# A change to a kernel

A Trainium2 kernel in Tile for eight cores. Each change is traced through the code before it is run; then its result is given, and at the end why.

## The inputs

From the reference program:

~~~python
kernel_name = 'mk_seq_preln_d1_jaxref_r8_8da034'
_drawn_inputs = setup_float32
def setup_float32(seed: int=0):
    np.random.seed(seed)
    _w = jnp.asarray
    def _L0_attn_setup():
        import jax, jax.numpy as jnp
        import numpy as np
        import math
        NUM_HEADS = 8
        EMB = 128
        HEAD_DIM = 128
        B, T = (1, 512)
        def sinusoidal_pe(T, d, dtype=jnp.float32):
            pos = jnp.arange(T, dtype=dtype)[:, None]
            inv_freq = jnp.exp(-math.log(10000.0) * jnp.arange(0, d, 2, dtype=dtype) / d)
            ang = pos * inv_freq[None, :]
            pe = jnp.zeros((T, d), dtype=dtype)
            pe = pe.at[:, 0::2].set(jnp.sin(ang))
            pe = pe.at[:, 1::2].set(jnp.cos(ang))
            return pe
        key = jax.random.key(0)
        ks = jax.random.split(key, 6)
        s = lambda fan_in: 1.0 / math.sqrt(fan_in)
        x = jax.random.normal(ks[0], (B, T, EMB), dtype=jnp.float32)
        Wq = jax.random.normal(ks[1], (EMB, NUM_HEADS * HEAD_DIM), dtype=jnp.float32) * s(EMB)
        bq = jax.random.normal(ks[2], (NUM_HEADS * HEAD_DIM,), dtype=jnp.float32) * s(EMB)
        Wkv = jax.random.normal(ks[3], (EMB, 2 * HEAD_DIM), dtype=jnp.float32) * s(EMB)
        bkv = jax.random.normal(ks[4], (2 * HEAD_DIM,), dtype=jnp.float32) * s(EMB)
        Wo = jax.random.normal(ks[5], (NUM_HEADS * HEAD_DIM, EMB), dtype=jnp.float32) * s(NUM_HEADS * HEAD_DIM)
        return {'x': x, 'Wq': Wq, 'bq': bq, 'Wkv': Wkv, 'bkv': bkv, 'Wo': Wo}
    _L0_attn_in = _L0_attn_setup()
    def _L0_ffn_setup():
        import jax, jax.numpy as jnp
        import numpy as np
        NUM_EXPERTS_TOTAL = 9
        TOP_K = 2
        key = jax.random.key(0)
        k0, k1, k2, k3, k4 = jax.random.split(key, 5)
        B, S, H, I = (2, 256, 128, 352)
        E = NUM_EXPERTS_TOTAL
        x = jax.random.normal(k0, (B, S, H), dtype=jnp.float32)
        Wr = jax.random.normal(k1, (H, E), dtype=jnp.float32) * 0.02
        Wg = jax.random.normal(k2, (E, H, I), dtype=jnp.float32) * 0.02
        Wu = jax.random.normal(k3, (E, H, I), dtype=jnp.float32) * 0.02
        Wd = jax.random.normal(k4, (E, I, H), dtype=jnp.float32) * 0.02
        return {'x': x, 'Wr': Wr, 'Wg': Wg, 'Wu': Wu, 'Wd': Wd}
    _L0_ffn_in = _L0_ffn_setup()
    _d = {'L0_attn_x': _L0_attn_in['x'], 'L0_attn_Wq': _L0_attn_in['Wq'], 'L0_attn_bq': _L0_attn_in['bq'], 'L0_attn_Wkv': _L0_attn_in['Wkv'], 'L0_attn_bkv': _L0_attn_in['bkv'], 'L0_attn_Wo': _L0_attn_in['Wo'], 'L0_ffn_Wr': _L0_ffn_in['Wr'], 'L0_ffn_Wg': _L0_ffn_in['Wg'], 'L0_ffn_Wu': _L0_ffn_in['Wu'], 'L0_ffn_Wd': _L0_ffn_in['Wd']}
    _x0 = _d['L0_attn_x']
    _d['L0_attn_x'] = jax.random.normal(jax.random.fold_in(jax.random.key(0), 1), (8, 512, 128), dtype=_x0.dtype)
    del _x0
    return _d
def setup_float32(seed=0):
    import zlib
    import numpy as np
    out = dict(_drawn_inputs(seed))
    spreads = {}
    factors = {'L0_attn_bq': 2.984,
     'L0_ffn_Wr': 8.0,
     'L0_ffn_Wg': 8.0,
     'L0_ffn_Wu': 8.0,
     'L0_ffn_Wd': 8.0}
    for name, (base, spread) in spreads.items():
        noise = np.random.default_rng([zlib.crc32(name.encode()), seed]).standard_normal(out[name].shape)
        drawn = base * np.exp(spread * noise) if base else spread * noise
        out[name] = jnp.asarray(drawn.astype(out[name].dtype))
    for name, factor in factors.items():
        out[name] = (out[name] * factor).astype(out[name].dtype)
    return out
def setup_inputs():
    return {k: jnp.asarray(v).astype(jnp.bfloat16) for k, v in setup_float32(0).items()}
~~~

## The kernel

This version passes the check below.

~~~python
import math
from contextlib import ExitStack
import numpy as np
import concourse.bass as bass
from concourse import mybir
F32 = mybir.dt.float32
BF = mybir.dt.bfloat16
FH = mybir.dt.float16
ACT = mybir.ActivationFunctionType
ALU = mybir.AluOpType
AX = mybir.AxisListType
T, E, H, NE, I = 512, 128, 8, 9, 352
NT = T // 128
SCALE = 1.0 / math.sqrt(128)
SHIFT = 6.0
ORDER = [3, 2, 1, 0]
LAG = 4
NWARM = 14
def input_shard_spec():
    return {"L0_attn_x": (("core_a", "core_b", "hbm"), None, None)}
def _pe_table():
    pos = np.arange(T, dtype=np.float64)[:, None]
    f = np.exp(-math.log(10000.0) * np.arange(0, E, 2, dtype=np.float64) / E)
    pe = np.zeros((T, E), np.float64)
    pe[:, 0::2] = np.sin(pos * f)
    pe[:, 1::2] = np.cos(pos * f)
    return np.ascontiguousarray(pe.T).astype(np.float16)
class Flow:
    def __init__(self):
        self.t = 0.0
        self.due = []
    def flush(self, upto):
        while self.due and self.due[0][0] <= upto:
            _, stages = self.due.pop(0)
            self.run(stages)
    def run(self, stages):
        cost, fn = stages[0][1:3]
        fn()
        self.t += cost
        if len(stages) > 1:
            self.side(stages[1:])
    def side(self, stages):
        self.due.append((self.t + stages[0][0], stages))
        self.due.sort(key=lambda d: d[0])
    def main(self, cost, fn):
        self.flush(self.t)
        fn()
        self.t += cost
def kernel(tc, ins, outs):
    nc = tc.nc
    x, out = ins["L0_attn_x"], outs[0]
    Wq, bq, Wkv, bkv, Wo = (ins["L0_attn_" + n] for n in ("Wq", "bq", "Wkv", "bkv", "Wo"))
    Wr, Wg, Wu, Wd = (ins["L0_ffn_" + n] for n in ("Wr", "Wg", "Wu", "Wd"))
    ident_d = nc.inline_tensor(np.eye(128, dtype=np.float16), "ident")
    pe_d = nc.inline_tensor(_pe_table(), "pet")
    sel = np.zeros((128, NE, 128), np.float16)
    for e in range(NE):
        sel[e, e, :] = 1
    sel_d = nc.inline_tensor(sel, "sel")
    with ExitStack() as st:
        cp = st.enter_context(tc.sbuf_pool(name="const", bufs=1))
        sp = st.enter_context(tc.sbuf_pool(name="small", bufs=4))
        wp = st.enter_context(tc.sbuf_pool(name="work", bufs=4))
        nc.scalar.preload_act_table_set("exp_and_others")
        xt = cp.tile([128, NT, E], BF, name="xt")
        xr = x[0].rearrange("(t p) e -> p t e", p=128)
        nc.sync.dma_start(out=xt[:, 0:2], in_=xr[:, 0:2])
        nc.scalar.dma_start(out=xt[:, 2:4], in_=xr[:, 2:4])
        ident = cp.tile([128, 128], FH, name="identt")
        nc.sync.dma_start(out=ident[:], in_=ident_d[:, :])
        wkv = cp.tile([128, 256], BF, name="wkv")
        nc.scalar.dma_start(out=wkv[:], in_=Wkv[:, :])
        wq = cp.tile([128, 1024], BF, name="wq")
        nc.sync.dma_start(out=wq[:], in_=Wq[:, :])
        brow = cp.tile([10, 128], BF, name="brow")
        nc.scalar.dma_start(out=brow[0:8, :], in_=bq.rearrange("(h d) -> h d", d=128))
        nc.sync.dma_start(out=brow[8:10, :], in_=bkv.rearrange("(h d) -> h d", d=128))
        pet = cp.tile([128, T], FH, name="pett")
        nc.scalar.dma_start(out=pet[:], in_=pe_d[:, :])
        wo = cp.tile([128, H, E], BF, name="wo")
        nc.sync.dma_start(out=wo[:], in_=Wo.rearrange("(h d) e -> d h e", d=128))
        wr = cp.tile([128, NE], BF, name="wr")
        nc.sync.dma_start(out=wr[:], in_=Wr[:, :])
        selt = cp.tile([128, NE, 128], FH, name="selt")
        nc.sync.dma_start(out=selt[:], in_=sel_d[:, :, :])
        wg = cp.tile([128, NE, 384], BF, name="wg")
        wu = cp.tile([128, NE, 384], BF, name="wu")
        wd = cp.tile([128, NE, 3, E], BF, name="wd")
        for e0 in range(0, NE, 3):
            nc.sync.dma_start(out=wg[:, e0:e0 + 3, 0:I], in_=Wg[e0:e0 + 3].rearrange("e h i -> h e i"))
            nc.sync.dma_start(out=wu[:, e0:e0 + 3, 0:I], in_=Wu[e0:e0 + 3].rearrange("e h i -> h e i"))
        nc.sync.dma_start(out=wd[:, :, 0, :], in_=Wd[:, 0:128, :].rearrange("e i h -> i e h"))
        nc.sync.dma_start(out=wd[:, :, 1, :], in_=Wd[:, 128:256, :].rearrange("e i h -> i e h"))
        nc.sync.dma_start(out=wd[0:96, :, 2, :], in_=Wd[:, 256:352, :].rearrange("e i h -> i e h"))
        warm = cp.tile([128, 512], BF, name="warm")
        nc.vector.memset(warm[:], 0.0)
        mhalf = cp.tile([128, 4], F32, name="mhalf")
        nc.gpsimd.memset(mhalf[:], -0.5)
        vwo = cp.tile([128, NT, H, 129], FH, name="vwo")
        nc.gpsimd.memset(vwo[:, :, :, 128:129], 1.0)
        nc.gpsimd.memset(wg[:, :, I:384], 0.0)
        nc.gpsimd.memset(wu[:, :, I:384], 0.0)
        nc.gpsimd.memset(wd[96:128, :, 2, :], 0.0)
        cwT = cp.tile([128, T], FH, name="cwT")
        nc.gpsimd.memset(cwT[:], 0.0)
        def rstd(var, n):
            ve = sp.tile([128, n], F32, name="bve%d" % n)
            nc.vector.tensor_scalar(ve[:], var, 1e-5, None, op0=ALU.add)
            rs = sp.tile([128, n], F32, name="brs%d" % n)
            nc.gpsimd.tensor_tensor(rs[:], ve[:], mhalf[:, 0:n], op=ALU.pow)
            return rs
        xn = cp.tile([128, NT, E], FH, name="xn")
        xnT = cp.tile([128, T], FH, name="xnT")
        kT = cp.tile([128, T], FH, name="kT")
        vT = cp.tile([128, T], FH, name="vT")
        qT = cp.tile([128, H, T], FH, name="qT")
        bT = cp.tile([128, 10], F32, name="bT")
        identb = cp.tile([128, 128], BF, name="identb")
        x1p = cp.tile([128, NT, E], F32, name="x1p")
        x2 = cp.tile([128, NT, E], FH, name="x2")
        x2T = cp.tile([128, T], FH, name="x2T")
        lrec = cp.tile([128, NT, H], F32, name="lrec")
        cw = cp.tile([128, NT, NE], FH, name="cw")
        of = cp.tile([128, NT, E], BF, name="of")
        every = cp.tile([128, NT, 8, E], BF, name="every")
        pp = st.enter_context(tc.psum_pool(name="ps", bufs=1))
        TAGS = {"mm": 3, "po0": 1, "po1": 1, "po2": 1, "ch": 2}
        def bank(tag, name, dt=F32):
            return pp.tile([128, 512 if dt == F32 else 1024], dt, name=name, tag=tag, bufs=TAGS[tag])
        fl = Flow()
        eng = mybir.EngineType
        ms = tc.manual_schedule(engines={eng.PE, eng.Activation})
        st.enter_context(ms)
        pwm = bank("mm", "pwm")
        for _ in range(NWARM):
            nc.tensor.matmul(pwm[:], warm[:, 0:128], warm[:], start=True, stop=True)
        mvs = []
        for t in range(NT):
            stt = sp.tile([128, 6], F32, name="bst")
            nc.vector.bn_stats(stt[:], xt[:, t, :])
            if t % 2 == 0:
                mv = sp.tile([128, 2, 2], F32, name="bmv")
                mvs.append(mv)
            nc.vector.bn_aggr(mv[:, t % 2, :], stt[:])
        for g in range(2):
            rs = rstd(mvs[g][:, :, 1], 2)
            for t in (2 * g, 2 * g + 1):
                nc.vector.tensor_scalar(xn[:, t, :], xt[:, t, :], mvs[g][:, t % 2, 0:1], rs[:, t % 2:t % 2 + 1],
                                        op0=ALU.subtract, op1=ALU.mult)
            pt = bank("ch", "pt", FH)
            for t in (2 * g, 2 * g + 1):
                nc.tensor.transpose(pt[:, (t % 2) * 128:(t % 2) * 128 + 128], xn[:, t, :], ident[:])
            (nc.vector.tensor_copy if g else nc.scalar.copy)(xnT[:, g * 256:(g + 1) * 256], pt[:, 0:256])
        nc.vector.tensor_copy(identb[:], ident[:])
        pb = bank("po2", "pb", BF)
        nc.tensor.transpose(pb[:, 0:10], brow[:], identb[0:10, 0:10])
        nc.vector.tensor_copy(bT[:], pb[:, 0:10])
        def kproj(tag):
            pk = bank(tag, "pk")
            nc.tensor.matmul(pk[:], wkv[:, 0:128], xnT[:], start=True, stop=True)
            nc.vector.scalar_tensor_tensor(kT[:], pk[:], bT[:, 8:9], pet[:], op0=ALU.add, op1=ALU.add)
        def vproj(tag):
            pv = bank(tag, "pv")
            nc.tensor.matmul(pv[:], wkv[:, 128:256], xnT[:], start=True, stop=True)
            nc.scalar.activation(vT[:], pv[:], ACT.Identity, bias=bT[:, 9:10])
        def qproj(h, tag):
            pq = bank(tag, "pq")
            if h % 2 == 1:
                nc.tensor.matmul(pq[:], wq[:, h * 128:(h + 1) * 128], xnT[:], start=True, stop=True)
                nc.vector.scalar_tensor_tensor(qT[:, h, :], pq[:], bT[:, h:h + 1], pet[:], op0=ALU.add, op1=ALU.add)
            else:
                nc.tensor.matmul(pq[:], ident[:], pet[:], start=True, stop=False)
                nc.tensor.matmul(pq[:], wq[:, h * 128:(h + 1) * 128], xnT[:], start=False, stop=True)
                nc.scalar.activation(qT[:, h, :], pq[:], ACT.Identity, bias=bT[:, h:h + 1])
        def vwoproj(t, hh, tag, on_act):
            pw = bank(tag, "pw")
            nc.tensor.matmul(pw[:], vT[:, t * 128:(t + 1) * 128],
                             wo[:, hh * 4:hh * 4 + 4, :].rearrange("p h e -> p (h e)"), start=True, stop=True)
            (nc.scalar.copy if on_act else nc.vector.tensor_copy)(
                vwo[:, t, hh * 4:hh * 4 + 4, 0:128], pw[:].rearrange("p (h e) -> p h e", e=128))
        pTs, pos = {}, {}
        def score(i, hh, kt):
            ps = bank("mm", "ps")
            pT = wp.tile([128, 4, 128], FH, name="pT", bufs=9)
            pTs[i, hh, kt] = pT
            nc.tensor.matmul(ps[:], kT[:, kt * 128:(kt + 1) * 128],
                             qT[:, hh * 4:hh * 4 + 4, i * 128:(i + 1) * 128], start=True, stop=True)
            nc.scalar.activation(pT[:].rearrange("p h q -> p (h q)"), ps[:], ACT.Exp, bias=-SHIFT, scale=SCALE)
            if kt == i:
                nc.gpsimd.affine_select(pT[:], pT[:], pattern=[[0, 4], [1, 128]], compare_op=ALU.is_ge,
                                        fill=0.0, base=0, channel_multiplier=-1)
        def pv(i, hh, kt, first, last):
            if i not in pos:
                pos[i] = [bank("po%d" % b, "po%d" % b) for b in range(3)]
            po, pT = pos[i], pTs.pop((i, hh, kt))
            for h in range(hh * 4, hh * 4 + 4):
                c = (h % 3) * 129
                nc.tensor.matmul(po[h // 3][:, c:c + 129], pT[:, h - hh * 4, :], vwo[:, kt, h, :],
                                 start=(first and h % 3 == 0), stop=last, skip_group_check=True)
        oscs = {}
        def norm(i, b, n):
            if i not in oscs:
                oscs[i] = wp.tile([128, H, E], FH, name="osc", bufs=2)
            v = pos[i][b][:, 0:387].rearrange("p (h c) -> p h c", c=129)[:, 0:n, :]
            nc.vector.reciprocal(lrec[:, i, b * 3:b * 3 + n], v[:, :, 128])
            nc.vector.tensor_tensor(oscs[i][:, b * 3:b * 3 + n, :], v[:, :, 0:128],
                                    lrec[:, i, b * 3:b * 3 + n].unsqueeze(2).to_broadcast([128, n, 128]), op=ALU.mult)
        def chain(i):
            S = {}
            def headsum():
                px = S["px"] = bank("ch", "px")
                nc.tensor.matmul(px[:, 0:128], identb[:], xt[:, i, :], start=True, stop=False)
                for h in range(H):
                    nc.tensor.matmul(px[:, 0:128], ident[:], oscs[i][:, h, :], start=False, stop=(h == H - 1))
                stt = sp.tile([128, 6], F32, name="bst")
                nc.vector.bn_stats(stt[:], px[:, 0:128])
                mv = sp.tile([128, 2], F32, name="bmv2")
                nc.vector.bn_aggr(mv[:], stt[:])
                rs = rstd(mv[:, 1:2], 1)
                nc.vector.tensor_scalar(x2[:, i, :], px[:, 0:128], mv[:, 0:1], rs[:], op0=ALU.subtract, op1=ALU.mult)
            def tr():
                nc.scalar.copy(x1p[:, i, :], S["px"][:, 0:128])
                pt = S["pt"] = bank("ch", "pt2", FH)
                nc.tensor.transpose(pt[:, 0:128], x2[:, i, :], ident[:])
                nc.vector.tensor_copy(x2T[:, i * 128:(i + 1) * 128], pt[:, 0:128])
            def logits():
                pl = bank("ch", "pl")
                nc.tensor.matmul(pl[:, 0:NE], x2T[:, i * 128:(i + 1) * 128], wr[:], start=True, stop=True)
                lg = S["lg"] = sp.tile([128, NE], F32, name="lg")
                nc.vector.tensor_copy(lg[:], pl[:, 0:NE])
                mx = S["mx"] = sp.tile([128, 8], F32, name="mx")
                nc.vector.max(mx[:], lg[:])
                d = S["d"] = sp.tile([128, 1], F32, name="d")
                nc.vector.tensor_scalar(d[:], mx[:, 0:1], mx[:, 1:2], None, op0=ALU.subtract)
            def top2():
                lg, mx = S["lg"], S["mx"]
                th = sp.tile([128, 1], F32, name="th")
                nc.scalar.activation(th[:], S["d"][:], ACT.Tanh, scale=0.5)
                w2 = sp.tile([128, 1], F32, name="w2")
                nc.vector.tensor_scalar(w2[:], th[:], -0.5, 0.5, op0=ALU.mult, op1=ALU.add)
                a = sp.tile([128, NE], F32, name="a")
                nc.vector.tensor_scalar(a[:], lg[:], mx[:, 0:1], th[:], op0=ALU.is_ge, op1=ALU.mult)
                b = sp.tile([128, NE], F32, name="b")
                nc.vector.tensor_scalar(b[:], lg[:], mx[:, 1:2], w2[:], op0=ALU.is_ge, op1=ALU.mult)
                nc.vector.tensor_add(cw[:, i, :], a[:], b[:])
            def cwt():
                pc = bank("ch", "pc", FH)
                nc.tensor.transpose(pc[0:NE, 0:128], cw[:, i, :], ident[:])
                nc.vector.tensor_copy(cwT[0:NE, i * 128:(i + 1) * 128], pc[0:NE, 0:128])
            fl.side([(1.5, 0.6, headsum), (2.2, 0.07, tr), (0.7, 0.04, logits), (0.8, 0, top2), (1.2, 0.07, cwt, i)])
        units = []
        for i in ORDER:
            for hh in range(2):
                s = [(i, hh, kt) for kt in range(i, -1, -1)]
                units.append((s, s if i == 0 else [s[1], s[0]] + s[2:]))
        S = [u for s, _ in units[0:4] + units[6:8] + units[4:6] for u in s]
        P = []
        for _, p in units:
            for n, u in enumerate(p):
                P.append((u, n == 0, n == len(p) - 1))
        def emit_pv():
            (i, hh, kt), first, last = P.pop(0)
            fl.main(0.53, lambda: pv(i, hh, kt, first, last))
            if last:
                if hh == 0:
                    norm(i, 0, 3)
                else:
                    norm(i, 1, 3)
                    norm(i, 2, 2)
                    chain(i)
        def emit_s():
            if S:
                u = S.pop(0)
                fl.main(0.263, lambda: score(*u))
        kproj("mm")
        qproj(0, "po0")
        qproj(1, "mm")
        qproj(2, "po1")
        qproj(3, "po2")
        vproj("ch")
        emit_s()
        vwoproj(3, 0, "po0", False)
        vwoproj(2, 0, "ch", True)
        emit_s()
        qproj(4, "po1")
        qproj(5, "po2")
        vwoproj(1, 0, "ch", False)
        emit_s()
        qproj(6, "po0")
        qproj(7, "ch")
        vwoproj(0, 0, "po1", False)
        emit_s()
        vwoproj(3, 1, "po2", False)
        vwoproj(2, 1, "ch", True)
        emit_pv()
        vwoproj(1, 1, "ch", False)
        emit_s()
        emit_pv()
        vwoproj(0, 1, "ch", True)
        while P:
            emit_s()
            emit_pv()
        nc.scalar.preload_act_table_set("silu_and_others")
        xss, hds, pouts = {}, {}, {}
        gb = [0]
        def bcast(i, e0):
            if e0 == 0:
                xss[i] = wp.tile([128, NE, 128], FH, name="xs", bufs=2)
            pbc = bank("mm", "pbc")
            for e in range(e0, e0 + 3):
                nc.tensor.matmul(pbc[:, (e - e0) * 128:(e - e0 + 1) * 128], selt[:, e, :], cwT[:, i * 128:(i + 1) * 128],
                                 start=(e == e0), stop=True, skip_group_check=True)
            nc.vector.tensor_tensor(xss[i][:, e0:e0 + 3, :], pbc[:, 0:384].rearrange("p (e t) -> p e t", t=128),
                                    x2T[:, i * 128:(i + 1) * 128].unsqueeze(1).to_broadcast([128, 3, 128]), op=ALU.mult)
        def gateup(i, e):
            pg = bank("po%d" % (gb[0] % 2), "pg")
            gb[0] += 1
            pu = bank("mm", "pu")
            for c in range(3):
                nc.tensor.matmul(pg[:, c * 128:(c + 1) * 128], wg[:, e, c * 128:(c + 1) * 128], x2T[:, i * 128:(i + 1) * 128],
                                 start=(c == 0), stop=True, skip_group_check=True)
            for c in range(3):
                nc.tensor.matmul(pu[:, c * 128:(c + 1) * 128], wu[:, e, c * 128:(c + 1) * 128], xss[i][:, e, :],
                                 start=(c == 0), stop=True, skip_group_check=True)
            sg = wp.tile([128, 384], BF, name="sg", bufs=6)
            nc.scalar.activation(sg[:], pg[:, 0:384], ACT.Silu)
            hd = hds[i, e] = wp.tile([128, 384], BF, name="hd", bufs=7)
            if e % 4 == 1:
                uc = wp.tile([128, 384], BF, name="uc")
                nc.scalar.copy(uc[:], pu[:, 0:384])
                nc.gpsimd.tensor_tensor(hd[:], sg[:], uc[:], op=ALU.mult)
            else:
                nc.vector.tensor_mul(hd[:], sg[:], pu[:, 0:384])
        def down(i, e):
            if not pouts:
                pouts[0] = bank("po2", "pout")
            hd = hds.pop((i, e))
            po = pouts[0][:, i * 128:(i + 1) * 128]
            for c in range(3):
                nc.tensor.matmul(po, hd[:, c * 128:(c + 1) * 128], wd[:, e, c, :],
                                 start=(e == 0 and c == 0), stop=(e == NE - 1 and c == 2), skip_group_check=True)
            if e == NE - 1:
                k = ORDER.index(i)
                nc.vector.tensor_add(of[:, i, :], po, x1p[:, i, :])
                cc.remote_dma_broadcast_einops(every[:, i], of[:, i, :], remote_sem=cc.sems[k], repeat="R p f -> S p R f")
        with tc.collective(replica_groups=[list(range(8))], shared_outs=[every[:]], sems=NT) as cc:
            steps = [(i, e) for i in ORDER for e in range(NE)]
            for e0 in (0, 3, 6):
                fl.main(0.2, lambda: bcast(ORDER[0], e0))
            for n in range(len(steps) + LAG):
                if n < len(steps):
                    i, e = steps[n]
                    k = ORDER.index(i)
                    fl.main(0.4, lambda: gateup(i, e))
                    if k + 1 < NT and e >= 5 and e < 8:
                        if e == 5:
                            while any(True for d in fl.due if d[1][-1][3] == ORDER[k + 1]):
                                fl.flush(fl.due[0][0])
                        fl.main(0.2, lambda: bcast(ORDER[k + 1], (e - 5) * 3))
                if n >= LAG:
                    fl.main(0.2, lambda: down(*steps[n - LAG]))
            for k, i in enumerate(ORDER):
                cc.wait_inc(cc.sems[k], 16, acquire=[every[:, i]])
                nc.sync.dma_start(out=out[:, i * 128:(i + 1) * 128, :].rearrange("r p e -> p r e"), in_=every[:, i])
~~~

## The check

Each version is built for the chip and then run in the instruction-level simulator with its race detector on. The run must end, and the outputs must be finite and agree with the reference within bounds. A version can fail by a data race, a semaphore race, a deadlock, NaN or inf, wrong values, a read of memory that it has not written, or a refusal by the build. The simulator fills memory that was never written with NaN and refuses most reads of bytes that still belong to an earlier tile. Tile gives a tile its slot at its first write; tiles of one tag take their slots in the order in which the code first writes them, while other ready work may be reordered; a deadlock over slots is found when the kernel is built.

## Change 1, to the kernel above

~~~diff
--- before.py
+++ after.py
@@ -28,22 +28,19 @@
 class Flow:
     def __init__(self):
         self.t = 0.0
+        self.n = 0
         self.due = []
-    def flush(self, upto):
-        while self.due and self.due[0][0] <= upto:
-            _, stages = self.due.pop(0)
-            self.run(stages)
-    def run(self, stages):
-        cost, fn = stages[0][1:3]
+    def at(self, delay, fn, cost=0.0):
+        self.n += 1
+        self.due.append((self.t + delay, self.n, fn, cost))
+        self.due.sort(key=lambda d: d[:2])
+    def step(self):
+        when, _, fn, cost = self.due.pop(0)
         fn()
         self.t += cost
-        if len(stages) > 1:
-            self.side(stages[1:])
-    def side(self, stages):
-        self.due.append((self.t + stages[0][0], stages))
-        self.due.sort(key=lambda d: d[0])
     def main(self, cost, fn):
-        self.flush(self.t)
+        while self.due and self.due[0][0] <= self.t:
+            self.step()
         fn()
         self.t += cost
 def kernel(tc, ins, outs):
@@ -81,6 +78,8 @@
         nc.sync.dma_start(out=wo[:], in_=Wo.rearrange("(h d) e -> d h e", d=128))
         wr = cp.tile([128, NE], BF, name="wr")
         nc.sync.dma_start(out=wr[:], in_=Wr[:, :])
+        wrh = cp.tile([128, NE], BF, name="wrh")
+        nc.gpsimd.tensor_scalar(wrh[:], wr[:], 0.5, None, op0=ALU.mult)
         selt = cp.tile([128, NE, 128], FH, name="selt")
         nc.sync.dma_start(out=selt[:], in_=sel_d[:, :, :])
         wg = cp.tile([128, NE, 384], BF, name="wg")
@@ -129,7 +128,7 @@
             return pp.tile([128, 512 if dt == F32 else 1024], dt, name=name, tag=tag, bufs=TAGS[tag])
         fl = Flow()
         eng = mybir.EngineType
-        ms = tc.manual_schedule(engines={eng.PE, eng.Activation})
+        ms = tc.manual_schedule(engines={eng.PE, eng.Activation, eng.DVE})
         st.enter_context(ms)
         pwm = bank("mm", "pwm")
         for _ in range(NWARM):
@@ -198,56 +197,78 @@
                 nc.tensor.matmul(po[h // 3][:, c:c + 129], pT[:, h - hh * 4, :], vwo[:, kt, h, :],
                                  start=(first and h % 3 == 0), stop=last, skip_group_check=True)
         oscs = {}
-        def norm(i, b, n):
+        def norm(i, b, n, on_act=False):
             if i not in oscs:
                 oscs[i] = wp.tile([128, H, E], FH, name="osc", bufs=2)
             v = pos[i][b][:, 0:387].rearrange("p (h c) -> p h c", c=129)[:, 0:n, :]
             nc.vector.reciprocal(lrec[:, i, b * 3:b * 3 + n], v[:, :, 128])
-            nc.vector.tensor_tensor(oscs[i][:, b * 3:b * 3 + n, :], v[:, :, 0:128],
-                                    lrec[:, i, b * 3:b * 3 + n].unsqueeze(2).to_broadcast([128, n, 128]), op=ALU.mult)
+            if on_act:
+                for h in range(n):
+                    nc.scalar.activation(oscs[i][:, b * 3 + h, :], v[:, h, 0:128], ACT.Copy,
+                                         scale=lrec[:, i, b * 3 + h:b * 3 + h + 1])
+            else:
+                nc.vector.tensor_tensor(oscs[i][:, b * 3:b * 3 + n, :], v[:, :, 0:128],
+                                        lrec[:, i, b * 3:b * 3 + n].unsqueeze(2).to_broadcast([128, n, 128]), op=ALU.mult)
+        chained, active = set(), set()
         def chain(i):
+            q = slice(i * 128, (i + 1) * 128)
             S = {}
             def headsum():
-                px = S["px"] = bank("ch", "px")
-                nc.tensor.matmul(px[:, 0:128], identb[:], xt[:, i, :], start=True, stop=False)
+                if len(active) == 2:
+                    return fl.at(0.3, headsum, 0.6)
+                active.add(i)
+                ch = bank("ch", "ch")
+                px = S["px"] = ch[:, 0:128]
+                S["pt"] = ch[:, 128:192].bitcast(FH)
+                S["pl"] = ch[:, 192:192 + NE]
+                S["pc"] = ch[0:NE, 256:320].bitcast(FH)
+                nc.tensor.matmul(px, identb[:], xt[:, i, :], start=True, stop=False)
                 for h in range(H):
-                    nc.tensor.matmul(px[:, 0:128], ident[:], oscs[i][:, h, :], start=False, stop=(h == H - 1))
+                    nc.tensor.matmul(px, ident[:], oscs[i][:, h, :], start=False, stop=(h == H - 1))
+                fl.at(0.7, stats)
+                fl.at(0.8, lambda: nc.scalar.copy(x1p[:, i, :], px))
+            def stats():
                 stt = sp.tile([128, 6], F32, name="bst")
-                nc.vector.bn_stats(stt[:], px[:, 0:128])
-                mv = sp.tile([128, 2], F32, name="bmv2")
+                nc.vector.bn_stats(stt[:], S["px"])
+                mv = S["mv"] = sp.tile([128, 2], F32, name="bmv2")
                 nc.vector.bn_aggr(mv[:], stt[:])
-                rs = rstd(mv[:, 1:2], 1)
-                nc.vector.tensor_scalar(x2[:, i, :], px[:, 0:128], mv[:, 0:1], rs[:], op0=ALU.subtract, op1=ALU.mult)
+                S["rs"] = rstd(mv[:, 1:2], 1)
+                fl.at(1.3, normx)
+            def normx():
+                nc.vector.tensor_scalar(x2[:, i, :], S["px"], S["mv"][:, 0:1], S["rs"][:],
+                                        op0=ALU.subtract, op1=ALU.mult)
+                fl.at(0.4, tr, 0.07)
             def tr():
-                nc.scalar.copy(x1p[:, i, :], S["px"][:, 0:128])
-                pt = S["pt"] = bank("ch", "pt2", FH)
-                nc.tensor.transpose(pt[:, 0:128], x2[:, i, :], ident[:])
-                nc.vector.tensor_copy(x2T[:, i * 128:(i + 1) * 128], pt[:, 0:128])
+                nc.tensor.transpose(S["pt"], x2[:, i, :], ident[:])
+                fl.at(0.2, trc)
+            def trc():
+                nc.vector.tensor_copy(x2T[:, q], S["pt"])
+                fl.at(0.3, logits, 0.02)
             def logits():
-                pl = bank("ch", "pl")
-                nc.tensor.matmul(pl[:, 0:NE], x2T[:, i * 128:(i + 1) * 128], wr[:], start=True, stop=True)
-                lg = S["lg"] = sp.tile([128, NE], F32, name="lg")
-                nc.vector.tensor_copy(lg[:], pl[:, 0:NE])
+                nc.tensor.matmul(S["pl"], x2T[:, q], wrh[:], start=True, stop=True)
+                fl.at(0.2, top2)
+            def top2():
+                pl = S["pl"]
                 mx = S["mx"] = sp.tile([128, 8], F32, name="mx")
-                nc.vector.max(mx[:], lg[:])
-                d = S["d"] = sp.tile([128, 1], F32, name="d")
-                nc.vector.tensor_scalar(d[:], mx[:, 0:1], mx[:, 1:2], None, op0=ALU.subtract)
-            def top2():
-                lg, mx = S["lg"], S["mx"]
-                th = sp.tile([128, 1], F32, name="th")
-                nc.scalar.activation(th[:], S["d"][:], ACT.Tanh, scale=0.5)
-                w2 = sp.tile([128, 1], F32, name="w2")
-                nc.vector.tensor_scalar(w2[:], th[:], -0.5, 0.5, op0=ALU.mult, op1=ALU.add)
-                a = sp.tile([128, NE], F32, name="a")
-                nc.vector.tensor_scalar(a[:], lg[:], mx[:, 0:1], th[:], op0=ALU.is_ge, op1=ALU.mult)
-                b = sp.tile([128, NE], F32, name="b")
-                nc.vector.tensor_scalar(b[:], lg[:], mx[:, 1:2], w2[:], op0=ALU.is_ge, op1=ALU.mult)
-                nc.vector.tensor_add(cw[:, i, :], a[:], b[:])
+                nc.vector.max(mx[:], pl)
+                th = S["th"] = sp.tile([128, 1], F32, name="th")
+                nc.scalar.activation(th[:], mx[:, 1:2], ACT.Tanh, scale=-1.0, bias=mx[:, 0:1])
+                m2 = S["m2"] = sp.tile([128, NE], F32, name="m2")
+                nc.vector.tensor_scalar(m2[:], pl, mx[:, 1:2], 0.5, op0=ALU.is_ge, op1=ALU.mult)
+                m1 = S["m1"] = sp.tile([128, NE], F32, name="m1")
+                nc.vector.scalar_tensor_tensor(m1[:], pl, mx[:, 0:1], m2[:], op0=ALU.is_ge, op1=ALU.subtract)
+                fl.at(0.6, weights)
+            def weights():
+                nc.vector.scalar_tensor_tensor(cw[:, i, :], S["m1"][:], S["th"][:], S["m2"][:], op0=ALU.mult, op1=ALU.add)
+                fl.at(0.3, cwt, 0.07)
             def cwt():
-                pc = bank("ch", "pc", FH)
-                nc.tensor.transpose(pc[0:NE, 0:128], cw[:, i, :], ident[:])
-                nc.vector.tensor_copy(cwT[0:NE, i * 128:(i + 1) * 128], pc[0:NE, 0:128])
-            fl.side([(1.5, 0.6, headsum), (2.2, 0.07, tr), (0.7, 0.04, logits), (0.8, 0, top2), (1.2, 0.07, cwt, i)])
+                nc.tensor.transpose(S["pc"], cw[:, i, :], ident[:])
+                fl.at(0.2, cwc)
+            def cwc():
+                nc.vector.tensor_copy(cwT[0:NE, q], S["pc"])
+                chained.add(i)
+                active.remove(i)
+            fl.at(1.5, headsum, 0.6)
         units = []
         for i in ORDER:
             for hh in range(2):
@@ -263,10 +284,9 @@
             fl.main(0.53, lambda: pv(i, hh, kt, first, last))
             if last:
                 if hh == 0:
-                    norm(i, 0, 3)
+                    fl.at(0.15, lambda: norm(i, 0, 3, i == 0))
                 else:
-                    norm(i, 1, 3)
-                    norm(i, 2, 2)
+                    fl.at(0.15, lambda: (norm(i, 1, 3), norm(i, 2, 2, i < 2)))
                     chain(i)
         def emit_s():
             if S:
@@ -310,8 +330,9 @@
             for e in range(e0, e0 + 3):
                 nc.tensor.matmul(pbc[:, (e - e0) * 128:(e - e0 + 1) * 128], selt[:, e, :], cwT[:, i * 128:(i + 1) * 128],
                                  start=(e == e0), stop=True, skip_group_check=True)
-            nc.vector.tensor_tensor(xss[i][:, e0:e0 + 3, :], pbc[:, 0:384].rearrange("p (e t) -> p e t", t=128),
-                                    x2T[:, i * 128:(i + 1) * 128].unsqueeze(1).to_broadcast([128, 3, 128]), op=ALU.mult)
+            fl.at(0.35, lambda: nc.vector.tensor_tensor(
+                xss[i][:, e0:e0 + 3, :], pbc[:, 0:384].rearrange("p (e t) -> p e t", t=128),
+                x2T[:, i * 128:(i + 1) * 128].unsqueeze(1).to_broadcast([128, 3, 128]), op=ALU.mult))
         def gateup(i, e):
             pg = bank("po%d" % (gb[0] % 2), "pg")
             gb[0] += 1
@@ -330,35 +351,42 @@
                 nc.scalar.copy(uc[:], pu[:, 0:384])
                 nc.gpsimd.tensor_tensor(hd[:], sg[:], uc[:], op=ALU.mult)
             else:
-                nc.vector.tensor_mul(hd[:], sg[:], pu[:, 0:384])
+                fl.at(0.9, lambda: nc.vector.tensor_mul(hd[:], sg[:], pu[:, 0:384]))
         def down(i, e):
-            if not pouts:
-                pouts[0] = bank("po2", "pout")
+            k = ORDER.index(i)
+            if e == 0:
+                while k % 2 and len(active) == 2:
+                    fl.step()
+                pouts[i] = bank("ch" if k % 2 else "po2", "pout")
             hd = hds.pop((i, e))
-            po = pouts[0][:, i * 128:(i + 1) * 128]
+            po = pouts[i][:, 0:128]
             for c in range(3):
                 nc.tensor.matmul(po, hd[:, c * 128:(c + 1) * 128], wd[:, e, c, :],
                                  start=(e == 0 and c == 0), stop=(e == NE - 1 and c == 2), skip_group_check=True)
             if e == NE - 1:
-                k = ORDER.index(i)
-                nc.vector.tensor_add(of[:, i, :], po, x1p[:, i, :])
-                cc.remote_dma_broadcast_einops(every[:, i], of[:, i, :], remote_sem=cc.sems[k], repeat="R p f -> S p R f")
+                fl.at(0.3, lambda: done(i, k, po))
+        def done(i, k, po):
+            nc.vector.tensor_add(of[:, i, :], po, x1p[:, i, :])
+            cc.remote_dma_broadcast_einops(every[:, i], of[:, i, :], remote_sem=cc.sems[k], repeat="R p f -> S p R f")
         with tc.collective(replica_groups=[list(range(8))], shared_outs=[every[:]], sems=NT) as cc:
             steps = [(i, e) for i in ORDER for e in range(NE)]
+            while ORDER[0] not in chained:
+                fl.step()
             for e0 in (0, 3, 6):
-                fl.main(0.2, lambda: bcast(ORDER[0], e0))
+                fl.main(0.2, lambda e0=e0: bcast(ORDER[0], e0))
             for n in range(len(steps) + LAG):
                 if n < len(steps):
                     i, e = steps[n]
                     k = ORDER.index(i)
                     fl.main(0.4, lambda: gateup(i, e))
                     if k + 1 < NT and e >= 5 and e < 8:
-                        if e == 5:
-                            while any(True for d in fl.due if d[1][-1][3] == ORDER[k + 1]):
-                                fl.flush(fl.due[0][0])
+                        while ORDER[k + 1] not in chained:
+                            fl.step()
                         fl.main(0.2, lambda: bcast(ORDER[k + 1], (e - 5) * 3))
                 if n >= LAG:
                     fl.main(0.2, lambda: down(*steps[n - LAG]))
+            while fl.due:
+                fl.step()
             for k, i in enumerate(ORDER):
                 cc.wait_inc(cc.sems[k], 16, acquire=[every[:, i]])
                 nc.sync.dma_start(out=out[:, i * 128:(i + 1) * 128, :].rearrange("r p e -> p r e"), in_=every[:, i])
~~~

### Trace

1. Hunks in order.
 - `Flow`: a heap of single callbacks replaces staged lists; `step()` pops one.
 - `wrh` [128,9] BF: half of `wr`, made on GpSimd.
 - `manual_schedule` gains `eng.DVE`.
 - `norm`: an optional ScalarE path; calls deferred by 0.15.
 - `chain`: one "ch" bank per chain holds px (cols 0:128), pt (128:192 as fp16), pl (192:201), pc (256:320 as fp16); new tiles m1, m2; sets `active`, `chained`.
 - `bcast`: the DVE multiply is deferred 0.35. `gateup`: `tensor_mul` is deferred 0.9.
 - `down`: one bank per i, po2 for even k, "ch" for odd k; `done` deferred 0.3.
 - Driver loops wait on `chained`; a final drain of `fl.due`.

2. Closures. `lambda: norm(i, 0, 3, i == 0)` sits in `emit_pv`, whose i is local to that call. The multiplies in `bcast` and `gateup` capture function locals. `fl.main(0.4, lambda: gateup(i, e))` runs fn inside `main`. No late binding remains.

3. Is `hd` written before `down` reads it? Counting here and in steps 4 and 5 only the costs charged by `main`, with gateup(0) at time 0, the mul is due at 0.9. gateup(1), (2), (3) come at 0.4, 0.8, 1.2, so the flush before gateup(3), at the latest, emits mul(0). `down(0)` follows gateup(4), at 2.0. A middle step costs 0.6, so mul(n) is out about two steps later, against LAG 4. The last downs still flush through `main`. Each write is emitted first.

4. Is `xs` written before `gateup`? bcasts run at 0, 0.2, 0.4, multiplies due 0.35, 0.55, 0.75. gateup(0) at 0.6 reads `xss[i][:, 0, :]`, emitted at the 0.4 flush. Experts 6–8 come much later. For the next block, the bcast after e=7 is followed by down (0.2) and gateup(8), so its multiply is emitted at +0.4.

5. Tag "mm", three banks. The bcasts fill three; pu(0), pu(1), pu(2) at 0.6, 1.0, 1.4 reuse them after multiplies due 0.35, 0.55, 0.75. pu(3) at 1.8 reuses pu(0), whose mul was due 1.5. With bcasts interleaved from gateup(5) at t: bcast t+0.4, gateup(6) t+0.8, bcast t+1.2, with the first mul due t+0.9. Readers always precede the fourth writer.

6. Retry: `return fl.at(0.3, headsum, 0.6)` is still charged 0.6 by `step`, so a retry is due at once. Does that loop for ever? Each retry moves its due time up 0.6, so the finite due times of the active chains come first and `active.remove(i)` is reached. It ends, with the clock merely inflated.

7. Shared "ch" bank. A later `start=True` or transpose clears written bits of the whole bank, on the 32-partition quadrants its output touches, but leaves data, as the Trainium skill's PSUM page says; only later accumulation would suffer. The px readers (stats, `x1p` copy at +0.8, normx) are emitted before `tr`. pt is read by `trc` before `logits` through `x2T`; pl is read by top2 before `cwt` through `cw`. The `x1p` copy on ScalarE has no data link to the transpose, but both use one tile, and Tile serializes two engines on one bank of a tensor. The fp16 transposes have unit step, 128 columns, and 4-byte aligned starts.

8. "ch" slots with odd pouts. Could a headsum come after a pout while a chain is live? That would be a PE cycle: headsum would wait for cwc, fed by a later cwt, or for pout. `while ORDER[k + 1] not in chained` at n=5 forces chain i=2 complete, leaving at most i=1 active, so headsum(0) goes out about 0.3 later. The odd pout first appears at n=13, and `while k % 2 and len(active) == 2` frees a slot. At n=31, pout k=1 was read by `done` near n=22. No headsum follows a pout.

9. po banks. Scores total 20; five precede the loop, so the last three pvs have none before them. pv 17 ends i=1; `norm(1, …)` is due +0.15, but pv 18 (i=0) follows with no flush in between. PE thus first-writes the new po1 (head 3) in code before the old po1's reader is emitted. A slot cycle? A release depends on all accessors, so pv 18 waits for norm(1,1) on DVE. That norm needs only pv 17 and earlier, and everything ahead of it in the DVE list depends on earlier PE work. pv 19's po2 waits for the ScalarE norm similarly. No cycle on per-engine orders; a globally ordered scheduler could balk, but no printed line shows one.

10. osc, two slots. headsum(2) is due 1.5 after pv 13, near pv 16. The osc(0) write comes after pv 18, so its slot's reader precedes it. norm is due at 0.15 and headsum at 1.5 from the same clock, so osc is written before it is summed.

11. DVE in code order up to the chains: each reader is emitted after its producer. GpSimd's `wrh` waits only for a DMA; Tile orders it.

12. Arithmetic. Logits are halved exactly. th = tanh(mx0−mx1) equals the old tanh(0.5·d). The top expert: m2=0.5, m1=0.5, giving 0.5+0.5th. The second: m1=−0.5, giving 0.5−0.5th. Others 0. Same as before.

13. Operands. Every DVE operation has at most one PSUM tensor input (pl with SBUF m2). ACT.Copy takes a [128,1] scale pointer, which ACTIVATE allows, and every set holds copy. GpSimd sees only SBUF. Tanh after the silu preload could already occur in the passing code.

14. Semaphores: `done` keeps `cc.sems[k]`, one broadcast per k, and `while fl.due` drains all before the waits.

15. Weighing: no fault was followed to an end. The riskiest access is pv 18's early claim of po1, closed by norm(1,1) depending only on earlier PE work; next is the odd pout in "ch", closed by the `chained` and `active` loops. The forecast is a pass, with slot deadlock as the residual risk.

Verdict before the run: it passes the check (chance of passing: 69 in 100).

### Result

The version passed the check.

## Why change 1 passed

A near version deadlocked:

~~~text
concourse.bass_interp.DeadlockException: Deadlock detected!
Tile pc_645 (needed by I-646, InstMatmult from kernel.py::261) is waiting for a slot of tag 'ch' of pool 'ps' (bufs=2); all of that tag's slots are held by px_565, px_610.
If the tiles on a line above must be live at the same time, raise bufs= for their tag or give some of them another tag.
Core 0, ins I-649, InstMatmult from kernel.py::336 deadlocked waiting for instruction I-646, InstMatmult from kernel.py::261 to start in instruction I-649
Core 0, ins I-650, InstMatmult from kernel.py::336 deadlocked waiting for instruction I-649, InstMatmult from kernel.py::336 to start in instruction I-650
[cut]
~~~

From that version to this one:

~~~diff
--- before.py
+++ after.py
@@ -210,17 +210,25 @@
                 nc.vector.tensor_tensor(oscs[i][:, b * 3:b * 3 + n, :], v[:, :, 0:128],
                                         lrec[:, i, b * 3:b * 3 + n].unsqueeze(2).to_broadcast([128, n, 128]), op=ALU.mult)
-        chained = set()
+        chained, active = set(), set()
         def chain(i):
             q = slice(i * 128, (i + 1) * 128)
             S = {}
             def headsum():
-                px = S["px"] = bank("ch", "px")
-                nc.tensor.matmul(px[:, 0:128], identb[:], xt[:, i, :], start=True, stop=False)
+                if len(active) == 2:
+                    return fl.at(0.3, headsum, 0.6)
+                active.add(i)
+                ch = bank("ch", "ch")
+                px = S["px"] = ch[:, 0:128]
+                S["pt"] = ch[:, 128:192].bitcast(FH)
+                S["pl"] = ch[:, 192:192 + NE]
+                S["pc"] = ch[0:NE, 256:320].bitcast(FH)
+                nc.tensor.matmul(px, identb[:], xt[:, i, :], start=True, stop=False)
                 for h in range(H):
-                    nc.tensor.matmul(px[:, 0:128], ident[:], oscs[i][:, h, :], start=False, stop=(h == H - 1))
+                    nc.tensor.matmul(px, ident[:], oscs[i][:, h, :], start=False, stop=(h == H - 1))
                 fl.at(0.7, stats)
+                fl.at(0.8, lambda: nc.scalar.copy(x1p[:, i, :], px))
             def stats():
                 stt = sp.tile([128, 6], F32, name="bst")
-                nc.vector.bn_stats(stt[:], S["px"][:, 0:128])
+                nc.vector.bn_stats(stt[:], S["px"])
                 mv = S["mv"] = sp.tile([128, 2], F32, name="bmv2")
                 nc.vector.bn_aggr(mv[:], stt[:])
@@ -228,21 +236,18 @@
                 fl.at(1.3, normx)
             def normx():
-                nc.vector.tensor_scalar(x2[:, i, :], S["px"][:, 0:128], S["mv"][:, 0:1], S["rs"][:],
+                nc.vector.tensor_scalar(x2[:, i, :], S["px"], S["mv"][:, 0:1], S["rs"][:],
                                         op0=ALU.subtract, op1=ALU.mult)
                 fl.at(0.4, tr, 0.07)
             def tr():
-                nc.scalar.copy(x1p[:, i, :], S["px"][:, 0:128])
-                pt = S["pt"] = bank("ch", "pt2", FH)
-                nc.tensor.transpose(pt[:, 0:128], x2[:, i, :], ident[:])
+                nc.tensor.transpose(S["pt"], x2[:, i, :], ident[:])
                 fl.at(0.2, trc)
             def trc():
-                nc.vector.tensor_copy(x2T[:, q], S["pt"][:, 0:128])
+                nc.vector.tensor_copy(x2T[:, q], S["pt"])
                 fl.at(0.3, logits, 0.02)
             def logits():
-                pl = S["pl"] = bank("ch", "pl")
-                nc.tensor.matmul(pl[:, 0:NE], x2T[:, q], wrh[:], start=True, stop=True)
+                nc.tensor.matmul(S["pl"], x2T[:, q], wrh[:], start=True, stop=True)
                 fl.at(0.2, top2)
             def top2():
-                pl = S["pl"][:, 0:NE]
+                pl = S["pl"]
                 mx = S["mx"] = sp.tile([128, 8], F32, name="mx")
                 nc.vector.max(mx[:], pl)
@@ -258,10 +263,10 @@
                 fl.at(0.3, cwt, 0.07)
             def cwt():
-                pc = S["pc"] = bank("ch", "pc", FH)
-                nc.tensor.transpose(pc[0:NE, 0:128], cw[:, i, :], ident[:])
+                nc.tensor.transpose(S["pc"], cw[:, i, :], ident[:])
                 fl.at(0.2, cwc)
             def cwc():
-                nc.vector.tensor_copy(cwT[0:NE, q], S["pc"][0:NE, 0:128])
+                nc.vector.tensor_copy(cwT[0:NE, q], S["pc"])
                 chained.add(i)
+                active.remove(i)
             fl.at(1.5, headsum, 0.6)
         units = []
@@ -351,4 +356,6 @@
             k = ORDER.index(i)
             if e == 0:
+                while k % 2 and len(active) == 2:
+                    fl.step()
                 pouts[i] = bank("ch" if k % 2 else "po2", "pout")
             hd = hds.pop((i, e))
~~~

The easiest place to break was the two-slot PSUM tag "ch". In the near version `headsum`, `tr`, `logits` and `cwt` each made their own "ch" tile, while several chains could overlap. Its message shows the result: pc_645, needed by I-646, waits while px_565 and px_610 hold both slots, and I-649, then I-650, queue behind I-646.

A px is released only after all its readers: `stats`, `normx` and, in `tr`, the `x1p` copy. PE, Activation and DVE are under `manual_schedule`, so they follow code order. The holders are likely two other chains whose last readers sit behind work that needs I-646 first; the message prints neither those readers nor the closing edge.

The passing version takes one bank per chain and carves px, pt, pl and pc from it, so a live chain never asks for another. `if len(active) == 2: return fl.at(0.3, headsum, 0.6)` stops a third chain, and `active.remove(i)` runs only once `cwc`, the bank's last reader, is emitted. `while k % 2 and len(active) == 2` guards the odd `pout`, the tag's other late user. The rule, a claim waits until a slot's holder is released, comes from the message. Without these lines on this exact code: not run.

On a chip. No chip run of this version is shown, and a pass in the simulator leaves that open.

The trace in hindsight. Steps 7 and 8 decided it: the shared bank's readers end at `cwc`, and two live chains are the most that "ch" must hold. The residual slot-deadlock doubt, including step 9's early claim of po1, is settled for this build.

Step 5 is false in "with the first mul due t+0.9": for e=5, `if e % 4 == 1` holds, so `pu` is read at once by `nc.scalar.copy` and no deferred multiply exists. The conclusion stands: the bcast at t+2.0 reuses pu(6), whose multiply is due t+1.7.

Step 9 set aside how a globally ordered scheduler would act, which the printed code does not show. Step 8 is false in "leaving at most i=1 active, so headsum(0) goes out about 0.3 later": headsum(0) first falls due before `gateup` at n=1 with chains 2 and 1 live, and its retries, each charged 0.6, keep that one flush going until chain 2 reaches `cwc`, so headsum(0) goes out there and the loop at n=5 finds i=2 already in `chained`. The conclusion stands, since headsum(0) still precedes the odd `pout` at n=13.

To carry over. When chains that overlap in a manual schedule share a small PSUM tag, count the tiles each live chain may claim before its earlier ones are released, and check that the code caps live chains, and any other user of the tag, at the number of slots.
